# A change to a kernel

A Trainium2 kernel in raw Bass. Each change is traced through the code before it is run; then its result is given, and at the end why.

## The inputs

The reference program's inputs, by name, type and shape:

~~~text
x: float32 [16, 64, 128]
ctx_1024: float32 [16, 64, 128]
L0_xattn_igate_w: float32 [4, 384]
L0_xattn_igate_b: float32 [4]
L0_xattn_fgate_w: float32 [4, 384]
L0_xattn_fgate_b: float32 [4]
L0_xattn_out_w: float32 [128]
L0_ffn_input_ids: int32 [2, 64]
L0_ffn_gate_w: float32 [16, 128]
L0_ffn_gate_b: float32 [16]
L0_ffn_w13: float32 [16, 128, 128]
L0_ffn_w2: float32 [16, 128, 64]
L0_ffn_w13_s: float32 [128, 128]
L0_ffn_w2_s: float32 [128, 64]
L1_xattn_W_q: float32 [128, 128]
L1_xattn_b_q: float32 [128]
L1_xattn_W_k: float32 [128, 128]
L1_xattn_b_k: float32 [128]
L1_xattn_W_v: float32 [128, 128]
L1_xattn_b_v: float32 [128]
L1_xattn_W_o: float32 [128, 128]
L1_xattn_b_o: float32 [128]
L1_ffn_router_w: float32 [8, 128]
L1_ffn_w1: float32 [8, 512, 128]
L1_ffn_w2: float32 [8, 128, 512]
~~~

## The kernel

This version passes the check below. Parts that the changes do not touch are left out, as marked.

~~~python
import math
from contextlib import ExitStack
import concourse.bass as bass
from concourse import mybir
ALU = mybir.AluOpType
ACT = mybir.ActivationFunctionType
# ... lines 7 to 12 stand in the diff
S = 64
NB = 16
NT = NB * S // P
G = 2
TG = NT // G
N = TG * P
NQ = N // 2
NBG = NB // G
H0, D0 = 4, 32
H1, D1 = 16, 8
X0, TOP0 = 16, 4
# ... lines 24 to 29 stand in the diff
VS = 64.0
# ... lines 31 to 35 left out
LOWEST = -1e30
# ... lines 37 to 53 stand in the diff
        ctxT = sb("ctxT", [P, NB * S])
        pk = sb("pk", [P, PACK_W])
        rw = sb("rw", [P, 2 * NQ + H0 * P])
        wq = sb("wq", [P, 4, E])
        cz = sb("cz", [P, S], BF16)
        idh = sb("idh", [P, P], F16)
        idb = sb("idb", [P, P], BF16)
        sel0 = sb("sel0", [P, PAIRS, P], F16)
        def pc(name, rows_=P):
            a, b = PACK[name]
            return pk[0:rows_, a:b]
        ident = pc("ident")
        reset_mul, reset_add = rw[:, 0:NQ], rw[:, NQ:2 * NQ]
        head_sel = rw[:, 2 * NQ:].rearrange("a (h s) -> a h s", h=H0)
# ... lines 68 to 74 stand in the diff
                    cols *= n
                cols = cols * (2 if dt == F16 else 4) // 4
                a = arena[0:shape[0], at[life]:at[life] + cols]
                at[life] += cols
                assert at[life] <= width, (name, at)
                if dt == F16:
                    a = a.bitcast(F16)
                if len(shape) > 2:
                    dims = " ".join(f"d{i}" for i in range(len(shape) - 1))
# ... lines 84 to 91 stand in the diff
        rstd = sb("rstd", [P, NT])
        minus_half = sb("minus_half", [P, 16])
        xn = sb("xn", [P, NT, E])
# ... lines 95 to 124 left out
        khi = xhi = sb("xhi", [P, NB * S], F16)
        klo = xlo = sb("xlo", [P, NB * S], F16)
        kS = sb("kS", [P, 4, NB * S], F16)
        kM = sb("kM", [P, H1, NB * S], F16)
        wqr = sb("wqr", [P, 4, P])
        bks = sb("bks", [P, 1])
# ... lines 131 to 136 stand in the diff
        plo = work(2, [P, 2, H1 * S], F16)
        pT = work(2, [P, 2, 2, H1 * S], F16)
# ... lines 139 to 148 left out
        rt = sb("rt", [P, G, 6, TG, X0])
        top = sb("top", [P, G, TG, 8])
        rsum = sb("rsum", [P, G, TG])
# ... lines 152 to 165 stand in the diff
            rdiff gates z_ready az_ready ez_ready ln_ready c_ready cmax_ready cm_ready en_ready
            cbc stT sttok_ready dpre dexp s0 cmat_ready cTp cT_ready o0 hsq_ready h_var h_ln h_rstd vmean_ready v0_ready v1_copied v1_biased bvs_ready
            fill_chain stat_chain row_chain head_chain route_chain
            logits lexp comb_zero comb_ready combTp combT_ready xhi_ready xlo_ready
# ... lines 170 to 176 stand in the diff
        def chain(eng, own):
            count = [0]
            def link(ins):
                count[0] += 1
                ins.then_inc(own, 1)
                eng.wait_ge(own, count[0])
# ... lines 183 to 189 stand in the diff
        def qbank(c, jj):
# ... lines 191 to 193 left out
        def logit_bank(k, g):
# ... lines 195 to 208 stand in the diff
            return slice(g * TG, (g + 1) * TG)
        @block.sync
        def _(sp):
            sp.dma_start(xr[:, gt(0), :], x_v[:, gt(0), :]).then_inc(in_x[0], 16)
            sp.dma_start(pk[:], pack).then_inc(s["in_pack"], 16)
            sp.dma_start(ctxT[:], ctx_t).then_inc(s["in_ctx"], 16)
            sp.dma_start(wq[:], qkvo).then_inc(s["in_qkvo"], 16)
            sp.dma_start(v0[:], ctx_v).then_inc(s["in_v"], 16)
# ... lines 217 to 243 stand in the diff
        def _(pool):
            fill = chain(pool, s["fill_chain"])
            def rsqrt(l, g):
                pool.wait_ge(s["var_ready"], l * G + g + 1)
                pool.tensor_tensor(rstd[:, gt(g)], ve[:, gt(g)], minus_half[:, 0:TG], ALU.pow).then_inc(s["rstd_ready"], 1)
# ... lines 249 to 294 left out
            pool.tensor_tensor(v1lo[:], v1[:], v1hi[:], ALU.subtract).then_inc(s["v1lo_ready"], 1)
            pool.wait_ge(s["in_qkvo"], 16)
            pool.wait_ge(s["kS_ready"], 16 * 16)
            for j in range(2, PAIRS):
# ... lines 299 to 301 left out
                if j == 7:
                    pool.tensor_scalar(wqr[:].rearrange("p j (r f) -> p j r f", f=32),
                                       wq[:, 0, :].rearrange("p (j f) -> p j f", f=32).unsqueeze(2).to_broadcast([P, 4, 4, 32]),
# ... lines 305 to 335 stand in the diff
            a.dma_start(rw[:], rows).then_inc(s["in_rows"], 16)
            a.dma_start(cz[:], causal).then_inc(s["in_cz"], 16)
            a.dma_start(idh[:], ident_h).then_inc(s["in_idh"], 16)
            a.dma_start(idb[:], ident_b).then_inc(s["in_idh"], 16)
            a.preload_act_table_set("natural_log_exp_and_others")
            def copy_xT(l, g, b):
                a.wait_ge(s["xnT_ready"], l * G + g + 1)
                a.activation(xT[:, tok(g)], bank(b), ACT.Copy).then_inc(s["xT_ready"], 1)
# ... lines 344 to 384 left out
            def split_x(l, k, g, b):
                copy_xT(l, g, b)
                a.wait_ge(s["kS_ready"], 16 * 16)
                a.activation(xhi[:, tok(g)], bank(b), ACT.Copy, scale=XS).then_inc(s["xhi_ready"], 1)
# ... lines 389 to 410 left out
            def silu_step(n, k):
                a.wait_ge(s["mm1"], n + 1)
                a.wait_ge(s["tmul"], reached(n - 1))
                a.activation(act[:, k, :], bank(k), ACT.Silu, scale=1 / (XS * XS)).then_inc(s["silu"], 1)
            def high_step(n, k):
                a.wait_ge(s["hmul"], n + 1)
                a.wait_ge(s["mm2"], reached(n - 1))
                a.activation(hhi[:, k, :], bank(4 + k), ACT.Copy).then_inc(s["hhi_r"], 1)
            def ffn0_step(n, k, last=False):
# ... lines 420 to 435 stand in the diff
                for j in range(2 * jj, 2 * jj + 2):
# ... lines 437 to 439 left out
                query_high(0, jj)
# ... lines 441 to 446 stand in the diff
                a.activation(oT[:], bank(7)[:, 0:P], ACT.Copy).then_inc(s["oT_ready"], 1)
            def exp_scores(t):
                a.wait_ge(s["ssub"], t + 1)
                a.wait_ge(s["pTp"], reached(2 * t - 2))
                a.activation(phi[:, t % 2, :], prob[:, t % 2, :], ACT.Exp, bias=log_ps[:], scale=D1 ** -0.5 / (AS * AS))\
                    .then_inc(s["phi_ready"], 1)
# ... lines 453 to 458 stand in the diff
            def copy_pT(t):
                for part in range(2):
                    a.wait_ge(s["pTp"], 2 * t + part + 1)
                    a.wait_ge(s["av"], reached(t - 1))
                    a.activation(pT[:, t % 2, part, :].bitcast(F32), bank(4 + part), ACT.Copy).then_inc(s["pT_ready"], 1)
            for i in range(NT + 4):
# ... lines 465 to 469 left out
                    copy_pT(i - 2)
# ... lines 471 to 501 stand in the diff
            row = chain(v, s["row_chain"])
            head = chain(v, s["head_chain"])
            route = chain(v, s["route_chain"])
# ... lines 505 to 516 left out
            def ln_apply(l, g):
# ... lines 518 to 520 left out
                for t in range(g * TG, (g + 1) * TG):
                    last = v.tensor_scalar(xn[:, t, :], xr[:, t, :], mv[:, t, 0:1], rstd[:, t:t + 1],
# ... lines 523 to 528 stand in the diff
            for g in range(G):
# ... lines 530 to 532 left out
            v.tensor_tensor(wgc[:], wgv[:, 1, :], wgv[:, 2, :], ALU.add).then_inc(s["wgc_ready"], 1)
            v.tensor_scalar(bks[:], pc("bk"), AS, None, ALU.mult)
            v.tensor_scalar(bqs[:], pc("bq"), AS, None, ALU.mult).then_inc(s["bqs_ready"], 1)
            v.tensor_scalar(owp[:], pc("out_w"), 1.0, None, ALU.add)
            v.tensor_scalar(bvs[:], pc("bv"), VS, None, ALU.mult).then_inc(s["bvs_ready"], 1)
# ... lines 538 to 552 left out
            v.tensor_tensor_scan(cmax, reset_add, crow, 0.0, ALU.add, ALU.max).then_inc(s["cmax_ready"], 1)
# ... lines 554 to 601 left out
            def low_x(l, k, g, b):
                v.wait_ge(s["xhi_ready"], k * G + g + 1)
                v.wait_ge(s["kS_ready"], 16 * 16)
                v.scalar_tensor_tensor(xlo[:, tok(g)], bank(b), XS, xhi[:, tok(g)], ALU.mult, ALU.subtract)\
                    .then_inc(s["xlo_ready"], 1)
# ... lines 607 to 656 left out
            def ffn0_step(n, k, last=False):
                if not last:
                    mul_step(n + 1, (k + 1) % 2)
                low_step(n, k)
                if not last:
                    gate_step(n + 1, (k + 1) % 2)
# ... lines 663 to 683 left out
                stat(v.tensor_tensor(xr[:, gt(g), :], xr[:, gt(g), :], pc("bo").unsqueeze(1).to_broadcast([P, TG, E]), ALU.add))
# ... lines 685 to 724 left out
            def numbers_only(t):
                v.wait_ge(s["min1"], t + 1)
                v.wait_ge(s["oTp"], reached(t - 1))
                v.scalar_tensor_tensor(o1c[:, t % 2, :], o1[:].rearrange("p h d -> p (h d)"), 0.0,
                                       o1n[:].rearrange("p h d -> p (h d)"), ALU.max, ALU.add).then_inc(s["o1_ready"], 1)
# ... lines 730 to 736 stand in the diff
                lv = bank(logit_bank(1, g))[:, 0:TG * X0].rearrange("p (t x) -> p t x", x=X0)[:, :, 0:X1]
                route(v.tensor_copy(r[:, 2], lv))
                for t in range(TG):
                    last = v.max(top[:, g, t, :], r[:, 2, t, :])
                route(last)
# ... lines 742 to 756 stand in the diff
                if 3 <= i < NT + 3:
# ... lines 758 to 781 left out
                    ln_apply(3, 0)
# ... lines 783 to 826 stand in the diff
            def keep_warm(b, count):
# ... lines 828 to 833 left out
            def transpose_norm(l, g, b):
                pe.wait_ge(s["xn_ready"], l * G + g + 1)
                for t in range(TG):
                    last = pe.transpose(bank(b)[:, t * P:(t + 1) * P], xn[:, g * TG + t, :], ident)
                last.then_inc(s["xnT_ready"], 1)
            def gates(g):
                pe.wait_ge(s["wgc_ready"], 1)
                rows = [slice(64 * g + 32 * hf, 64 * g + 32 * (hf + 1)) for hf in range(2)]
                ctx_g, x_g = (m[:, tok(g)].rearrange("p (t f k) -> p f t k", f=2, k=S) for m in (ctxT, xT))
                for i in range(2):
                    for hf in range(2):
                        mm(bank(4 * i + 1)[rows[hf], 0:NQ], wgc[:, 32 * i:32 * (i + 1)], ctx_g[:, hf], start=True, stop=False)
                pe.wait_ge(s["xT_ready"], g + 1)
                for i in range(2):
                    for hf in range(2):
                        last = mm(bank(4 * i + 1)[rows[hf], 0:NQ], wgv[:, 0, 32 * i:32 * (i + 1)], x_g[:, hf],
                                  start=False, stop=True)
                last.then_inc(s["gates"], 1)
# ... lines 852 to 925 left out
            def router(l, k, g, width, name):
                pe.wait_ge(s["xT_ready"], l * G + g + 1)
                for t in range(TG):
                    c = g * N + t * P
                    last = mm(bank(logit_bank(k, g))[:, t * X0:t * X0 + width], xT[:, c:c + P], pc(name), start=True, stop=True)
                last.then_inc(s["logits"], 1)
# ... lines 932 to 1027 left out
            def weighted_values(t):
# ... lines 1029 to 1031 left out
                for c in range(8):
                    o = bank(6)[:, c * 36:(c + 1) * 36]
                    hi, lo = (pT[:, t % 2, part, c * P:(c + 1) * P] for part in range(2))
# ... lines 1035 to 1038 left out
            def transpose_values(t):
                pe.wait_ge(s["o1_ready"], t + 1)
                pe.wait_ge(s["x_att"], reached(t))
                pe.wait_ge(s["qS_ready"], 16)
                pe.transpose(bank(7)[:, 0:P], o1c[:, t % 2, :], ident).then_inc(s["oTp"], 1)
# ... lines 1044 to 1070 stand in the diff
                    scores1(i)
# ... lines 1072 to 1078 left out
                if i >= 4:
# ... lines 1080 to 1089 stand in the diff
                    pe.wait_ge(s["ssub"], NT)
                    transpose_norm(3, 0, 0)
                    router(3, 1, 0, X1, "router_w")
                if i == NT + 1:
# ... lines 1094 to 1118 stand in the diff
    import concourse.bacc as bacc
# ... lines 1120 to 1124 left out
    pack = np.zeros((P, PACK_W), f32)
    def put(name, value):
        a, b = PACK[name]
        pack[:value.shape[0], a:b] = value.reshape(value.shape[0], b - a)
# ... lines 1129 to 1140 left out
    put("bq", np.tile(f["L1_xattn_b_q"].reshape(4, E // 4).T, (4, 1)))
# ... lines 1142 to 1144 left out
    put("bo", np.broadcast_to(f["L1_xattn_b_o"], (P, E)))
# ... lines 1146 to 1151 stand in the diff
    rows[:, NQ:2 * NQ] = np.where(starts, LOWEST, 0.0)
# ... lines 1153 to 1157 left out
    ctx_v = np.zeros((P, NB, 2, 66), f32)
# ... lines 1159 to 1163 left out
    w_first = np.zeros((PAIRS, P, 3 * P), f32)
    w13, w2 = f["L0_ffn_w13"], f["L0_ffn_w2"]
    half = w13.shape[1] // 2
    experts = [(w13[e], w2[e]) for e in range(X0)] + [(f["L0_ffn_w13_s"], f["L0_ffn_w2_s"])]
# ... lines 1168 to 1172 left out
    w_second = np.concatenate([f["L1_ffn_w1"].transpose(0, 2, 1),
                               f["L1_ffn_w2"].transpose(0, 2, 1).reshape(X1, FC, P, E).transpose(0, 2, 1, 3).reshape(X1, P, FC * E)], axis=2)
    qkvo = np.stack([f["L1_xattn_W_q"].T, f["L1_xattn_W_k"].T, f["L1_xattn_W_v"].T, f["L1_xattn_W_o"].T], axis=1)
    causal = np.where(np.arange(S)[None, :] > (np.arange(P) % S)[:, None], LOWEST, 0.0).astype(ml_dtypes.bfloat16)
    sel_first = np.zeros((P, PAIRS, P), np.float16)
# ... lines 1178 to 1191 stand in the diff
    args = {k: nc.dram_tensor(k, v.shape, mybir.dt.from_np(v.dtype), kind="ExternalInput").ap() for k, v in arrays.items()}
    out = nc.dram_tensor("out", (NB * S, E), F32, kind="ExternalOutput").ap()
    build_program(nc, out=out, **args)
    r = run_bass_kernel_spmd(nc, [arrays], core_ids=[0])
    return r.results[0]["out"].reshape(NB, S, E)
~~~

## The check

Each version is built for the chip and then run in the instruction-level simulator with its race detector on. The run must end, and the outputs must be finite and agree with the reference within bounds. A version can fail by a data race, a semaphore race, a deadlock, NaN or inf, wrong values, a read of memory that it has not written, or a refusal by the build. The simulator fills memory that was never written with NaN and refuses most reads of bytes that still belong to an earlier tile.

## Change 1, to the kernel above

~~~diff
--- before.py
+++ after.py
@@ -7,6 +7,7 @@
 F32 = mybir.dt.float32
 F16 = mybir.dt.float16
 BF16 = mybir.dt.bfloat16
+I32 = mybir.dt.int32
 AX_X = mybir.AxisListType.X
 P = 128
 E = 128
@@ -24,6 +25,9 @@
 PAIRS = X0 // 2 + 1
 X1 = 8
 FC = 4
+SLOTS = 15
+ROW = 264
+ORDER = (0, 1, 4, 5, 2, 3, 6, 7)
 XS = 256.0
 HS = 16.0
 AS = 64.0
@@ -37,17 +41,20 @@
 PACK = {}
 _at = 0
 for _name, _w in (("ident", 128), ("wg", 3 * 2 * 32), ("gb", 2), ("headmask", 4), ("bq", 4), ("bk", 1),
-                  ("out_w", 128), ("bv", 128), ("bo", 128), ("gate_b", 16), ("gate_w", 16), ("router_w", 8)):
+                  ("out_w", 128), ("bv", 128), ("bo", 128), ("gate_b", 16), ("gate_w", 16), ("router_w", 8),
+                  ("steps", 4), ("ends", 16), ("ones", 8)):
     PACK[_name] = (_at, _at + _w)
     _at += _w
 PACK_W = _at
-def build_program(nc, x, ctx_t, ctx_v, pack, rows, w_first, w_second, qkvo, causal, ident_h, ident_b, sel_first, sel_second, out):
+def build_program(nc, x, ctx_t, ctx_v, pack, rows, w_first, w_second, qkvo, causal, ident_h, ident_b, sel_first, sums, homes, fill, out):
     with ExitStack() as stack:
         def sb(name, shape, dt=F32):
             return stack.enter_context(nc.sbuf_tensor(name, shape, dt))
         def sem(name):
             return stack.enter_context(nc.semaphore(name))
         ps = stack.enter_context(nc.psum_tensor("ps", [P, 8, 512], F32))
+        slots_x = [nc.dram_tensor(f"slots_x{g}", (SLOTS * P, ROW), F16, kind="Internal").ap() for g in range(G)]
+        slots_y = [nc.dram_tensor(f"slots_y{g}", (2 * N + SLOTS * P, E), F32, kind="Internal").ap() for g in range(G)]
         def bank(n):
             return ps[:, n, :]
         xr = sb("xr", [P, NT, E])
@@ -68,7 +75,7 @@
         wgv = pc("wg").rearrange("p (c m) -> p c m", c=3)
         def shared(name, width):
             arena = sb(name, [P, width])
-            at = [0, 0, 0]
+            at = [0, 0, 0, 0]
             def take(life, shape, dt=F32):
                 cols = 1
                 for n in shape[1:]:
@@ -84,8 +91,8 @@
                     a = a.rearrange(f"p ({dims}) -> p {dims}", **{f"d{i}": n for i, n in enumerate(shape[1:])})
                 return a
             return take
-        kept = shared("keys_or_scores", 8 * NB * S)
-        work = shared("attention_or_experts", 11328)
+        kept = shared("keys_or_scores", 10 * NB * S)
+        work = shared("attention_or_experts", 8064)
         stats = sb("stats", [P, NT, 6])
         mv = sb("mv", [P, NT, 2])
         ve = sb("ve", [P, NT])
@@ -131,6 +138,7 @@
         v1 = sb("v1", [P, NB, 8, 18])
         bqs = sb("bqs", [P, 4])
         qS = kept(1, [P, 4, NB * S], F16)
+        we = kept(1, [P, X1, 2 * FC, 2, P], F16)
         rmax = sb("rmax", [P, 2, H1])
         prob = work(2, [P, 2, H1 * S])
         phi = work(2, [P, 2, H1 * S], F16)
@@ -152,14 +160,35 @@
         rrec = sb("rrec", [P, G, TG])
         combt = sb("combt", [P, G, TG, P], F16)
         combT = sb("combT", [P, G, N], F16)
-        gate1 = sb("gate1", [P, G, TG, X1])
+        tri = sb("tri", [P, 2, P], F16)
+        home = sb("home", [P, 2 * TG, 4], I32)
+        mask = sb("mask", [P, G, (TG + 1) * X1], F16)
+        place_i = sb("place_i", [P, G, TG, 2], I32)
+        owner_i = sb("owner_i", [P, G, 16], I32)
+        gate2 = sb("gate2", [P, G, 2, TG])
+        late = sb("late", [P, 2, 2 * N])
         raw = sb("raw", [P, 2, 2 * N])
         raws = kT
-        wsp = sb("wsp", [P, 2, 2, 2 * N], F16)
+        wsp = sb("wsp", [P, 2, 2, 3 * P], F16)
         act = work(1, [P, 2, N])
         gu = work(1, [P, 2, N])
-        hhi = work(1, [P, 4, N], F16)
-        hlo = work(1, [P, 4, N], F16)
+        hhi = work(1, [P, 2, N], F16)
+        hlo = work(1, [P, 2, N], F16)
+        kept_m = kM[:].rearrange("p h c -> p (h c)")
+        _a, _b, _c = G * TG * 2 * ROW, G * SLOTS * ROW, SLOTS * 2 * P
+        xrow = kept_m[:, 0:_a].rearrange("p (g t k c) -> p g t k c", g=G, t=TG, k=2)
+        xslot = kept_m[:, _a:_a + _b].rearrange("p (g n c) -> p g n c", g=G, n=SLOTS)
+        yrow = work(3, [P, G, SLOTS, E])
+        work(3, [P, 6144 - G * SLOTS * E])
+        xsT = [work(3, [P, SLOTS, 2, P], F16),
+               kept_m[:, _a + _b:_a + _b + _c].rearrange("p (n k c) -> p n k c", n=SLOTS, k=2)]
+        kept_s = kS[:].rearrange("p j c -> p (j c)")
+        ehi = kept_s[:, 0:4 * N].rearrange("p (k c) -> p k c", k=4)
+        elo = kept_s[:, 4 * N:8 * N].rearrange("p (k c) -> p k c", k=4)
+        yback = raw[:].rearrange("p j c -> p (j c)").rearrange("p (g k t c) -> p g k t c", g=G, k=2, t=TG)
+        v1_flat = v1[:].rearrange("p b c d -> p (b c d)")
+        staged = [ctxT[:], rw[:], v1_flat[:, 0:2 * N], v1_flat[:, 2 * N:4 * N], late[:, 0, :], late[:, 1, :], raw[:, 0, :], raw[:, 1, :]]
+        sorted_ = combt[:].rearrange("p g t c -> p (g t c)").bitcast(F32).rearrange("p (g c) -> p g c", g=G)
         names = """in_pack in_ctx in_rows in_v in_cz in_qkvo in_idh in_sel out_done
             ones_set idle_set var_ready rstd_ready xn_ready xnT_ready xT_ready
             wgc_ready ctxm_zero ctxm_ready kproj kT_ready khi_ready klo_ready kS_ready kM_ready kM_late wqr_ready vproj v1_zero v1hi_ready v1lo_ready bqs_ready
@@ -170,7 +199,8 @@
             raws_ready wsp_hi wsp_ready
             mm1 silu cbp tmul hmul hhi_r hlo_r mm2
             qproj qhi_ready qS_ready s1 smax ssub phi_ready sexp plo_ready pTp pT_ready av den1 rec1 mul1 min1 o1_ready oTp oT_ready oproj x_att bn3
-            raws1_ready wsp1_hi wsp1_ready mm1b gelu hhi1 hlo1 mm2b gate1_ready yacc""".split()
+            in_sums in_homes in_fill we_scaled we_hi we_lo homes_ready rows_hi rows_ready mask_ready rank_ready place_ready owner_ready
+            xsTp xsT_ready mm1b gelu hhi1 hlo1 mm2b y_ready summed""".split()
         s = {n: sem(n) for n in names}
         def reached(count):
             return max(count, 0) if type(count) is int else count
@@ -183,7 +213,11 @@
             return link
         in_x = [sem(f"in_x{g}") for g in range(G)]
         raw_ready = [sem(f"raw_ready{p}") for p in range(2)]
-        raw1_ready = [sem(f"raw1_ready{p}") for p in range(2)]
+        in_expert = [sem(f"in_expert{e}") for e in range(X1)]
+        in_slots = [[sem(f"in_slots{g}_{b}") for b in range(4)] for g in range(G)]
+        sent = [sem(f"sent{g}") for g in range(G)]
+        y_sent = [sem(f"y_sent{g}") for g in range(G)]
+        in_back = [sem(f"in_back{g}") for g in range(G)]
         block = stack.enter_context(nc.Block())
         x_v = x.rearrange("(t p) e -> p t e", p=P)
         out_v = out.rearrange("(t p) e -> p t e", p=P)
@@ -195,14 +229,14 @@
             return 7 if k and g else 4 * g + 1
         def gate_bank(k, g):
             return 4 * g + 2 if (k, g) == (1, 0) else 6 + g
-        def place(k, first):
-            if first and k < 16:
-                return k // 4 % 2, k // 8 % 2, k % FC
-            return k // 8 % 2, k // 4 % 2, k % FC
-        def before(q, first):
-            if first and q < 4:
-                return q if q % 2 else 0
-            return reached(q - 1)
+        def batch(b):
+            return range(4 * b, min(4 * b + 4, SLOTS))
+        def expert_half(e, q):
+            return we[:, e, q * FC:(q + 1) * FC, :, :], staged[e][:, q * N:(q + 1) * N].rearrange("p (c m) -> p c m", m=P)
+        def rank_at(g):
+            return bank((1, 7)[g])[:, 256:256 + (TG + 1) * X1]
+        def up_bank(n):
+            return bank((2, 3, 4, 0)[n % 4])
         def tok(g):
             return slice(g * N, (g + 1) * N)
         def gt(g):
@@ -217,27 +251,55 @@
             sp.dma_start(sel0[:], sel_first).then_inc(s["in_sel"], 16)
             for j in range(2):
                 sp.dma_start(raw[:, j, 0:3 * P], w_first[j, :, :]).then_inc(raw_ready[j], 16)
+            sp.dma_start(tri[:], sums).then_inc(s["in_sums"], 16)
+            sp.dma_start(home[:], homes).then_inc(s["in_homes"], 16)
+            def load_expert(e):
+                sp.dma_start(staged[e], w_second[e, :, :]).then_inc(in_expert[e], 16)
             sp.wait_ge(s["khi_ready"], 1)
             sp.wait_ge(s["klo_ready"], 1)
             for quad in range(4):
                 for j in range(4):
                     sp.dma_start(kS[quad * 32:(quad + 1) * 32, j, :], (khi, klo)[quad % 2][j * 32:(j + 1) * 32, :])\
                         .then_inc(s["kS_ready"], 16)
+            for e in (4, 5):
+                load_expert(e)
+            sp.wait_ge(s["ctxm_ready"], H0)
+            sp.wait_ge(s["vproj"], 4)
+            load_expert(0)
+            sp.wait_ge(s["cmax_ready"], 1)
+            sp.wait_ge(s["cbc"], G)
+            load_expert(1)
             with sp.Fori(1, PAIRS // 2) as i:
                 for p in range(2):
                     sp.wait_ge(s["wsp_ready"], i * 4 + 2 * (p - 1))
                     sp.dma_start(raw[:, p, 0:3 * P], w_first[bass.ds(i * 2 + p, 1), :, :]).then_inc(raw_ready[p], 16)
             sp.wait_ge(s["wsp_ready"], 2 * (PAIRS - 2))
             sp.dma_start(raw[:, 0, 0:3 * P], w_first[PAIRS - 1, :, :]).then_inc(raw_ready[0], 16)
+            sp.wait_ge(s["v1hi_ready"], 1)
+            sp.wait_ge(s["v1lo_ready"], 1)
+            for e in (2, 3):
+                load_expert(e)
+            for g in range(G):
+                sp.dma_start(slots_x[g], fill).then_inc(s["in_fill"], 16)
             sp.wait_ge(s["wsp_ready"], 2 * PAIRS)
-            for e in range(2):
-                sp.dma_start(raw[:, e, :], w_second[e, :, :]).then_inc(raw1_ready[e], 16)
-            with sp.Fori(1, X1 // 2) as i:
-                for p in range(2):
-                    sp.wait_ge(s["wsp1_ready"], i * 4 + 2 * (p - 1))
-                    sp.dma_start(raw[:, p, :], w_second[bass.ds(i * 2 + p, 1), :, :]).then_inc(raw1_ready[p], 16)
-            for g in range(G):
-                sp.wait_ge(s["yacc"], 2 * X1 - 1 + g)
+            for e in (6, 7):
+                load_expert(e)
+            def load_slots(g):
+                sp.wait_ge(sent[g], 16 * 2 * TG)
+                for b in range(4):
+                    n = batch(b)
+                    sp.dma_start(xslot[:, g, n.start:n.stop, :],
+                                 slots_x[g].rearrange("(n p) c -> p n c", p=P)[:, n.start:n.stop, :]).then_inc(in_slots[g][b], 16)
+            def load_results(g):
+                sp.wait_ge(s["we_lo"], X1)
+                sp.wait_ge(y_sent[g], 16 * SLOTS)
+                sp.dma_start(yback[:, g].rearrange("p k t c -> p (k t) c"),
+                             slots_y[g][0:2 * N, :].rearrange("(n p) c -> p n c", p=P)).then_inc(in_back[g], 16)
+            for g in range(G):
+                load_slots(g)
+            for g in range(G):
+                load_results(g)
+                sp.wait_ge(s["summed"], g + 1)
                 sp.dma_start(out_v[:, gt(g), :], xr[:, gt(g), :]).then_inc(s["out_done"], 16)
             sp.wait_ge(s["out_done"], 16 * G)
         @block.gpsimd
@@ -305,31 +367,47 @@
                                        AS, 1.0, ALU.mult, ALU.mult).then_inc(s["wqr_ready"], 1)
             for g in range(G):
                 rsqrt(2, g)
-            def split_expert(e, p, arrivals):
-                pool.wait_ge(raw1_ready[p], arrivals)
+            def low_expert(i):
+                e = ORDER[i]
+                pool.wait_ge(s["we_hi"], 2 * i + 2)
                 for q in range(2):
-                    c = slice(q * N, (q + 1) * N)
-                    n = 2 * e + q
-                    pool.wait_ge(s["wsp1_ready"], n)
-                    pool.tensor_scalar(raws[:, c], raw[:, p, c], XS, 1.0, ALU.mult, ALU.mult).then_inc(s["raws1_ready"], 1)
-                    pool.wait_ge((s["mm1b"], s["mm2b"])[q], 12 if e == 2 else reached(8 * e - 8))
-                    pool.tensor_scalar(wsp[:, p, 0, c], raw[:, p, c], XS, 1.0, ALU.mult, ALU.mult).then_inc(s["wsp1_hi"], 1)
-                    pool.wait_ge(s["raws1_ready"], n + 1)
-                    pool.wait_ge(s["wsp1_hi"], n + 1)
-                    pool.tensor_tensor(wsp[:, p, 1, c], raws[:, c], wsp[:, p, 0, c], ALU.subtract).then_inc(s["wsp1_ready"], 1)
+                    w, r = expert_half(e, q)
+                    last = pool.tensor_tensor(w[:, :, 1, :], r, w[:, :, 0, :], ALU.subtract)
+                last.then_inc(s["we_lo"], 1)
             pool.wait_ge(s["mm2"], 2 * PAIRS)
             pool.wait_ge(s["xn_ready"], 3 * G)
-            split_expert(0, 0, 16)
-            split_expert(1, 1, 16)
+            for i in range(4):
+                low_expert(i)
             for t in range(NT):
                 pool.wait_ge(s["sexp"], t + 1)
                 pool.wait_ge(s["pTp"], reached(2 * t - 2))
                 pool.tensor_tensor(plo[:, t % 2, :], prob[:, t % 2, :], phi[:, t % 2, :], ALU.subtract).then_inc(s["plo_ready"], 1)
+                if t < 2:
+                    low_expert(4 + t)
                 if t == NT - 2:
                     rsqrt(3, 0)
+            for i in range(6, X1):
+                low_expert(i)
+            def send_rows(g):
+                pool.wait_ge(s["in_fill"], 16 * G)
+                pool.wait_ge(s["rows_hi"], g + 1)
+                pool.wait_ge(s["rows_ready"], g + 1)
+                pool.wait_ge(s["place_ready"], g + 1)
+                for t in range(TG):
+                    for k in range(2):
+                        pool.indirect_dma_start(slots_x[g], bass.IndirectOffsetOnAxis(place_i[:, g, t, k:k + 1], 0),
+                                                xrow[:, g, t, k, :], None).then_inc(sent[g], 16)
+            def send_result(g, n):
+                pool.wait_ge(in_slots[g][n // 4], 16)
+                pool.wait_ge(s["y_ready"], SLOTS * g + n + 1)
+                pool.indirect_dma_start(slots_y[g], bass.IndirectOffsetOnAxis(xslot[:, g, n, 2 * P:2 * P + 2].bitcast(I32), 0),
+                                        yrow[:, g, n, :], None).then_inc(y_sent[g], 16)
+            send_rows(0)
             rsqrt(3, 1)
-            for e in range(2, X1):
-                split_expert(e, e % 2, 16 * (e // 2 + 1))
+            send_rows(1)
+            for g in range(G):
+                for n in range(SLOTS):
+                    send_result(g, n)
         @block.scalar
         def _(a):
             a.dma_start(xr[:, gt(1), :], x_v[:, gt(1), :]).then_inc(in_x[1], 16)
@@ -420,16 +498,28 @@
                 if not last:
                     silu_step(n + 1, (k + 1) % 2)
                 high_step(n, k)
+            def scale_expert(i, q):
+                e = ORDER[i]
+                r = staged[e][:, q * N:(q + 1) * N]
+                a.wait_ge(in_expert[e], 16)
+                a.activation(r, r, ACT.Copy, scale=XS).then_inc(s["we_scaled"], 1)
+            def high_expert(i, q):
+                a.wait_ge(s["we_scaled"], 2 * i + q + 1)
+                w, r = expert_half(ORDER[i], q)
+                a.activation(w[:, :, 0, :], r, ACT.Copy).then_inc(s["we_hi"], 1)
+            def split_expert(i):
+                for q in range(2):
+                    scale_expert(i, q)
+                for q in range(2):
+                    high_expert(i, q)
             silu_step(0, 0)
-            for n in range(4):
-                ffn0_step(n, n % 2)
-            with a.Fori(4, 4 * (PAIRS // 2), 4) as n:
-                for k in range(4):
-                    ffn0_step(n + k, k % 2)
-            n0 = 2 * (PAIRS - 1)
-            ffn0_step(n0, 0)
-            ffn0_step(n0 + 1, 1, last=True)
+            for n in range(2 * PAIRS):
+                ffn0_step(n, n % 2, last=(n == 2 * PAIRS - 1))
+                if n < 16:
+                    (scale_expert if n % 4 < 2 else high_expert)(n // 4, n % 2)
             a.preload_act_table_set("exp_and_others")
+            for i in range(4, 6):
+                split_expert(i)
             copy_xT(2, 0, 7)
             def query_high(c, jj):
                 a.wait_ge(s["qproj"], 2 * c + jj + 1)
@@ -441,6 +531,7 @@
             copy_xT(2, 1, 6)
             for jj in range(2):
                 query_high(1, jj)
+            split_expert(6)
             def copy_oT(t):
                 a.wait_ge(s["oTp"], t + 1)
                 a.wait_ge(s["oproj"], reached(t))
@@ -453,6 +544,11 @@
                 a.wait_ge(s["phi_ready"], t + 1)
                 a.activation(prob[:, t % 2, :], prob[:, t % 2, :], ACT.Exp, bias=log_ps[:], scale=D1 ** -0.5 / (AS * AS))\
                     .then_inc(s["sexp"], 1)
+            def rows_high(g):
+                a.wait_ge(s["xn_ready"], 3 * G + g + 1)
+                a.wait_ge(s["s1"], NT)
+                a.activation(xrow[:, g, :, :, 0:P], xn[:, gt(g), :].unsqueeze(2).to_broadcast([P, TG, 2, P]), ACT.Copy, scale=XS)\
+                    .then_inc(s["rows_hi"], 1)
             def gate_tanh(g):
                 a.wait_ge(s["rdiff"], g + 1)
                 a.activation(rt[:, g, 1, :, 0:X1], rt[:, g, 0, :, 0:X1], ACT.Tanh).then_inc(s["lexp"], 1)
@@ -471,31 +567,39 @@
                 if i < NT:
                     exp_scores(i)
                 if i == NT:
-                    split_x(3, 1, 0, 0)
+                    rows_high(0)
+                    copy_xT(3, 0, 0)
                 if i == NT + 1:
                     a.preload_act_table_set("gelu_and_others")
+                    split_expert(7)
                     gate_tanh(0)
-            def gelu_step(n, k):
+            def copy_slots(g, b):
+                a.wait_ge(s["xsTp"], 4 * g + b + 1)
+                n = batch(b)
+                a.activation(xsT[g][:, n.start:n.stop, :, :].rearrange("p n k c -> p (n k c)"),
+                             bank(6 + b % 2)[:, 0:len(n) * P].bitcast(F16), ACT.Copy).then_inc(s["xsT_ready"], 1)
+            def gelu_step(n):
                 a.wait_ge(s["mm1b"], n + 1)
-                a.activation(bank(k % 4), bank(k % 4), ACT.Gelu, scale=1 / (XS * XS)).then_inc(s["gelu"], 1)
-            def high1_step(n, k):
+                a.activation(up_bank(n), up_bank(n), ACT.Gelu, scale=1 / (XS * XS)).then_inc(s["gelu"], 1)
+            def high1_step(n):
                 a.wait_ge(s["gelu"], n + 1)
                 a.wait_ge(s["mm2b"], reached(n - 3))
-                a.activation(hhi[:, k % 4, :], bank(k % 4), ACT.Copy, scale=HS).then_inc(s["hhi1"], 1)
-            def expert_pair(base, first=False, last=False):
-                for k in range(16):
-                    if first and k == 1:
-                        split_x(3, 1, 1, 5)
-                    if first and k == 4:
-                        gate_tanh(1)
-                    if not (last and k == 15):
-                        gelu_step(base + (k + 1), k + 1)
-                    high1_step(base + k, k)
-            gelu_step(0, 0)
-            expert_pair(0, first=True)
-            with a.Fori(1, 3) as i:
-                expert_pair(i * 16)
-            expert_pair(48, last=True)
+                a.activation(ehi[:, n % 4, :], up_bank(n), ACT.Copy, scale=HS).then_inc(s["hhi1"], 1)
+            rows_high(1)
+            copy_xT(3, 1, 0)
+            for b in range(2):
+                copy_slots(0, b)
+            gelu_step(0)
+            for n in range(G * SLOTS):
+                if n + 1 < G * SLOTS:
+                    gelu_step(n + 1)
+                high1_step(n)
+                if n == 0:
+                    gate_tanh(1)
+                if n in (2, 6):
+                    copy_slots(0, n // 4 + 2)
+                if n in (SLOTS - 4, SLOTS - 2, SLOTS + 2, SLOTS + 6):
+                    copy_slots(1, {SLOTS - 4: 0, SLOTS - 2: 1, SLOTS + 2: 2, SLOTS + 6: 3}[n])
         @block.vector
         def _(v):
             stat = chain(v, s["stat_chain"])
@@ -523,6 +627,7 @@
                                            ALU.subtract, ALU.mult)
                 last.then_inc(s["xn_ready"], 1)
             v.memset(idle[:], 0.0).then_inc(s["idle_set"], 1)
+            v.memset(mask[:], 0.0)
             stat(v.memset(v1[:], 0.0))
             v.memset(v1[0:S, :, :, 8:9], VS)
             v.memset(v1[S:P, :, :, 17:18], VS).then_inc(s["v1_zero"], 1)
@@ -730,7 +835,19 @@
             def add_attention(t):
                 v.wait_ge(s["oproj"], t + 1)
                 v.tensor_tensor(xr[:, t, :], xr[:, t, :], bank(7)[:, P:2 * P], ALU.add).then_inc(s["x_att"], 1)
-            def route1_first(g):
+            def row_homes():
+                v.wait_ge(s["in_homes"], 16)
+                v.wait_ge(s["s1"], NT)
+                for g in range(G):
+                    last = v.tensor_copy(xrow[:, g, :, :, 2 * P:ROW].bitcast(I32), home[:].rearrange("p (t k) c -> p t k c", k=2))
+                last.then_inc(s["homes_ready"], 1)
+            def rows_low(g):
+                v.wait_ge(s["rows_hi"], g + 1)
+                for k in range(2):
+                    last = v.scalar_tensor_tensor(xrow[:, g, :, k, P:2 * P], xn[:, gt(g), :], XS, xrow[:, g, :, k, 0:P],
+                                                  ALU.mult, ALU.subtract)
+                last.then_inc(s["rows_ready"], 1)
+            def choose(g):
                 v.wait_ge(s["logits"], G + g + 1)
                 v.wait_ge(s["combTp"], G)
                 r = rt[:, g, :, :, 0:X1]
@@ -742,15 +859,51 @@
                 route(v.tensor_tensor(rsum[:, g, :].unsqueeze(2), top[:, g, :, 0:1], top[:, g, :, 1:2], ALU.add))
                 v.scalar_tensor_tensor(r[:, 0], rsum[:, g, :].unsqueeze(2).to_broadcast([P, TG, X1]), -0.5, r[:, 2],
                                        ALU.mult, ALU.add).then_inc(s["rdiff"], 1)
-            def route1_second(g):
-                r = rt[:, g, :, :, 0:X1]
                 route(v.memset(top[:, g, :, 2:], 3 * LOWEST))
                 for t in range(TG):
                     last = v.match_replace(r[:, 3, t, :], top[:, g, t, :], r[:, 2, t, :], LOWEST)
                 route(last)
+                v.tensor_scalar(mask[:, g, 0:TG * X1].rearrange("p (t x) -> p t x", x=X1), r[:, 3], LOWEST / 2, None, ALU.is_lt)\
+                    .then_inc(s["mask_ready"], 1)
                 route(v.tensor_scalar(r[:, 4], r[:, 3], LOWEST / 2, 0.5 / (XS * HS), ALU.is_lt, ALU.mult))
+            def place(g):
+                r = rt[:, g, :, :, 0:X1]
+                at = sorted_[:, g, :]
+                full = at[:, 0:32].rearrange("p (x m) -> p x m", m=4)
+                tiles, ends, base = at[:, 32:40], at[:, 40:48], at[:, 48:56]
+                slot = at[:, 64:96].rearrange("p (t x) -> p t x", x=X1)
+                mine = at[:, 96:128].rearrange("p (t x) -> p t x", x=X1)
+                past = at[:, 128:256].rearrange("p (n x) -> p n x", x=X1)
+                v.wait_ge(s["rank_ready"], g + 1)
+                ranks = rank_at(g)
+                rank, total = ranks[:, 0:TG * X1].rearrange("p (t x) -> p t x", x=X1), ranks[:, TG * X1:]
+                route(v.tensor_tensor(full, total.unsqueeze(2).to_broadcast([P, X1, 4]), pc("steps").unsqueeze(1).to_broadcast([P, X1, 4]),
+                                      ALU.is_gt))
+                route(v.tensor_reduce(tiles, full, AX_X, ALU.add))
+                route(v.tensor_tensor_scan(ends, pc("ones"), tiles, 0.0, ALU.mult, ALU.add))
+                route(v.tensor_tensor(base, ends, tiles, ALU.subtract))
+                route(v.scalar_tensor_tensor(slot, base.unsqueeze(1).to_broadcast([P, TG, X1]), float(P), rank, ALU.mult, ALU.add))
+                v.wait_ge(s["mask_ready"], g + 1)
+                route(v.tensor_tensor(mine, slot, mask[:, g, 0:TG * X1].rearrange("p (t x) -> p t x", x=X1), ALU.mult))
+                for t in range(TG):
+                    last = v.max(top[:, g, t, :], mine[:, t, :])
+                route(last)
+                v.tensor_scalar(place_i[:, g], top[:, g, :, 0:2], -1.0, None, ALU.add).then_inc(s["place_ready"], 1)
+                route(v.tensor_tensor(past, ends.unsqueeze(1).to_broadcast([P, 16, X1]), pc("ends").unsqueeze(2).to_broadcast([P, 16, X1]),
+                                      ALU.is_le))
+                own = rt[:, g, 5, 0, :]
+                route(v.tensor_reduce(own, past, AX_X, ALU.add))
+                v.tensor_scalar(owner_i[:, g, :], own, X1 - 1.0, None, ALU.min).then_inc(s["owner_ready"], 1)
+            def gates(g):
+                r = rt[:, g, :, :, 0:X1]
+                mine = sorted_[:, g, 96:128].rearrange("p (t x) -> p t x", x=X1)
                 v.wait_ge(s["lexp"], G + g + 1)
-                v.scalar_tensor_tensor(gate1[:, g], r[:, 1], 1.0, r[:, 4], ALU.add, ALU.mult).then_inc(s["gate1_ready"], 1)
+                route(v.scalar_tensor_tensor(r[:, 1], r[:, 1], 1.0, r[:, 4], ALU.add, ALU.mult))
+                route(v.tensor_tensor(r[:, 0], mine, top[:, g, :, 0:1].to_broadcast([P, TG, X1]), ALU.is_equal))
+                route(v.tensor_tensor(r[:, 0], r[:, 0], r[:, 1], ALU.mult))
+                route(v.tensor_reduce(gate2[:, g, 0, :], r[:, 0], AX_X, ALU.add))
+                route(v.tensor_reduce(gate2[:, g, 1, :], r[:, 1], AX_X, ALU.add))
+                route(v.tensor_tensor(gate2[:, g, 1, :], gate2[:, g, 1, :], gate2[:, g, 0, :], ALU.subtract))
             for i in range(NT + 4):
                 if i < NT:
                     largest(i)
@@ -783,44 +936,49 @@
                 if 3 <= i < NT + 3:
                     numbers_only(i - 3)
                 if i == NT:
-                    low_x(3, 1, 0, 0)
+                    row_homes()
+                    rows_low(0)
                 if i == NT + 1:
-                    route1_first(0)
-                    route1_second(0)
+                    choose(0)
+                if i == NT + 2:
+                    place(0)
             v.wait_ge(s["bn3"], NT)
             ln_variance(3, 1)
+            gates(0)
             ln_apply(3, 1)
-            def low1_step(n, k):
+            rows_low(1)
+            choose(1)
+            def low1_step(n):
                 v.wait_ge(s["hhi1"], n + 1)
                 v.wait_ge(s["mm2b"], reached(n - 3))
-                v.scalar_tensor_tensor(hlo[:, k % 4, :], bank(k % 4), HS, hhi[:, k % 4, :], ALU.mult, ALU.subtract)\
+                v.scalar_tensor_tensor(elo[:, n % 4, :], up_bank(n), HS, ehi[:, n % 4, :], ALU.mult, ALU.subtract)\
                     .then_inc(s["hlo1"], 1)
-            def add_expert(n, q, g, e):
+            def result_row(n):
                 v.wait_ge(s["mm2b"], n + 1)
-                v.wait_ge(s["gate1_ready"], g + 1)
-                v.wait_ge(s["yacc"], reached(q))
-                for t in range(TG):
-                    c = gate1[:, g, t, e:e + 1] if type(e) is int else gate1[:, g, t, bass.ds(e, 1)]
-                    x_t = xr[:, g * TG + t, :]
-                    last = v.scalar_tensor_tensor(x_t, bank(4 + g)[:, t * P:(t + 1) * P], c, x_t, ALU.mult, ALU.add)
-                last.then_inc(s["yacc"], 1)
-            def ffn1_expert_pair(base, q0, e, first=False):
-                for k in range(16):
-                    low1_step(base + k, k)
-                    if k % FC == 0 and not (first and k == 0):
-                        q = k // FC - 1
-                        p, g, _ = place(FC * q + 3, first) if q >= 0 else (-1, 1, 3)
-                        add_expert(base + (FC * q + 3), q0 + q, g, e + p)
-                    if first and k == 1:
-                        low_x(3, 1, 1, 5)
-                    if first and k == 3:
-                        route1_first(1)
-                        route1_second(1)
-            ffn1_expert_pair(0, 0, 0, first=True)
-            with v.Fori(1, 3) as i:
-                ffn1_expert_pair(i * 16, i * 4, i * 2)
-            ffn1_expert_pair(48, 12, X1 - 2)
-            add_expert(63, 15, 1, X1 - 1)
+                o = bank(5)[:, (n % 2) * 2 * P:(n % 2 + 1) * 2 * P]
+                v.tensor_reduce(yrow[:, n // SLOTS, n % SLOTS, :], o.rearrange("p (k m) -> p m k", k=2), AX_X, ALU.add)\
+                    .then_inc(s["y_ready"], 1)
+            def add_results(g):
+                v.wait_ge(in_back[g], 16)
+                for k in range(2):
+                    for t in range(TG):
+                        x_t = xr[:, g * TG + t, :]
+                        last = v.scalar_tensor_tensor(x_t, yback[:, g, k, t, :], gate2[:, g, k, t:t + 1], x_t, ALU.mult, ALU.add)
+                    if k == 0:
+                        route(last)
+                last.then_inc(s["summed"], 1)
+            for n in range(G * SLOTS):
+                if n == 2:
+                    place(1)
+                low1_step(n)
+                if n:
+                    result_row(n - 1)
+                if n == 4:
+                    gates(1)
+                if n == SLOTS + 11:
+                    add_results(0)
+            result_row(G * SLOTS - 1)
+            add_results(1)
         @block.tensor
         def _(pe):
             mm = pe.matmul
@@ -1044,27 +1202,53 @@
             def output_product(t):
                 pe.wait_ge(s["oT_ready"], t + 1)
                 mm(bank(7)[:, P:2 * P], oT[:], wq[:, 3, :], start=True, stop=True).then_inc(s["oproj"], 1)
-            def up1(n, e, q, k, first=False):
-                p, g, c = place(k, first)
-                pe.wait_ge(s["wsp1_ready"], 2 * (e + p) + 1)
+            def ranks(g):
+                pe.wait_ge(s["in_sums"], 16)
+                pe.wait_ge(s["mask_ready"], g + 1)
+                o = rank_at(g)
+                mm(o, tri[:, 0, :], mask[:, g, :], start=True, stop=False, skip_group_check=True)
+                for t in range(1, TG):
+                    mm(o[:, t * X1:TG * X1], tri[:, 1, :], mask[:, g, 0:(TG - t) * X1], start=False, stop=False, skip_group_check=True)
+                for t in range(TG):
+                    last = mm(o[:, TG * X1:], tri[:, 1, :], mask[:, g, t * X1:(t + 1) * X1], start=False, stop=(t == TG - 1),
+                              skip_group_check=True)
+                last.then_inc(s["rank_ready"], 1)
+            def owners(g):
+                pe.wait_ge(s["owner_ready"], g + 1)
+                _, found = nc.values_load_multi_w_load_instructions(
+                    owner_i[0:1, g, 0:SLOTS], engines=(mybir.EngineType.PE,), min_val=0, max_val=X1 - 1,
+                    skip_runtime_bounds_check_because="VectorE clamps the count of experts that end before a slot to the last expert")
+                return found
+            def transpose_slots(g, b):
+                pe.wait_ge(in_slots[g][b], 16)
+                pe.wait_ge(s["xsT_ready"], reached(4 * g + b - 1))
+                for i, n in enumerate(batch(b)):
+                    for k in range(2):
+                        c = (2 * i + k) * S
+                        last = pe.transpose(bank(6 + b % 2)[:, c:c + S].bitcast(F16), xslot[:, g, n, k * P:(k + 1) * P], idh[:])
+                last.then_inc(s["xsTp"], 1)
+            def weights(e, c, k):
+                return we[:, bass.ds(e, 1), c, k, :].rearrange("p a m -> p (a m)")
+            def up1(n, e):
+                g, i = n // SLOTS, n % SLOTS
+                pe.wait_ge(s["xsT_ready"], 4 * g + i // 4 + 1)
                 pe.wait_ge(s["hlo1"], reached(n - 3))
-                cs = slice(c * P, (c + 1) * P)
-                mm(bank(k % 4), wsp[:, p, 0, cs], xhi[:, tok(g)], start=True, stop=False)
-                mm(bank(k % 4), wsp[:, p, 0, cs], xlo[:, tok(g)], start=False, stop=False)
-                mm(bank(k % 4), wsp[:, p, 1, cs], xhi[:, tok(g)], start=False, stop=True).then_inc(s["mm1b"], 1)
-            def down1(n, e, q, k, first=False):
-                p, g, c = place(k, first)
-                cs = slice(N + c * P, N + (c + 1) * P)
-                pe.wait_ge(s["wsp1_ready"], 2 * (e + p) + 2)
+                for c in range(FC):
+                    o = up_bank(n)[:, c * P:(c + 1) * P]
+                    hi = weights(e, c, 0)
+                    mm(o, hi, xsT[g][:, i, 0, :], start=True, stop=False)
+                    mm(o, hi, xsT[g][:, i, 1, :], start=False, stop=False)
+                    last = mm(o, weights(e, c, 1), xsT[g][:, i, 0, :], start=False, stop=True)
+                last.then_inc(s["mm1b"], 1)
+            def down1(n, e):
                 pe.wait_ge(s["hlo1"], n + 1)
-                if c == 0:
-                    pe.wait_ge(s["yacc"], before(q, first))
-                for t in range(TG):
-                    ts = slice(t * P, (t + 1) * P)
-                    o = bank(4 + g)[:, ts]
-                    mm(o, hhi[:, k % 4, ts], wsp[:, p, 0, cs], start=(c == 0 and t == 0), stop=False, skip_group_check=True)
-                    mm(o, hhi[:, k % 4, ts], wsp[:, p, 1, cs], start=False, stop=False, skip_group_check=True)
-                    last = mm(o, hlo[:, k % 4, ts], wsp[:, p, 0, cs], start=False, stop=(c == FC - 1), skip_group_check=True)
+                pe.wait_ge(s["y_ready"], reached(n - 1))
+                o = bank(5)[:, (n % 2) * 2 * P:(n % 2 + 1) * 2 * P]
+                for c in range(FC):
+                    cs = slice(c * P, (c + 1) * P)
+                    both = we[:, bass.ds(e, 1), FC + c, :, :].rearrange("p a k m -> p (a k m)")
+                    mm(o, ehi[:, n % 4, cs], both, start=(c == 0), stop=False, skip_group_check=True)
+                    last = mm(o[:, 0:P], elo[:, n % 4, cs], weights(e, FC + c, 0), start=False, stop=(c == FC - 1), skip_group_check=True)
                 last.then_inc(s["mm2b"], 1)
             for i in range(NT + 4):
                 if i < NT:
@@ -1080,10 +1264,8 @@
                     transpose_values(i - 4)
                 if 2 <= i < NT + 2:
                     transpose_weights(i - 2)
-                if i == NT + 3:
-                    pe.wait_ge(s["xlo_ready"], G + 1)
-                    pe.wait_ge(s["xhi_ready"], G + 1)
-                    up1(0, 0, 0, 0, first=True)
+                if i == NT + 2:
+                    ranks(0)
                 if i >= 4:
                     output_product(i - 4)
                 if i == NT:
@@ -1094,25 +1276,28 @@
                     keep_warm(3, 16)
                 if i == NT + 2:
                     keep_warm(3, 8)
-            def expert_pair(e, first=False, last=False):
-                for k in range(16):
-                    if first and k == 0:
-                        pe.wait_ge(s["x_att"], NT)
-                        transpose_norm(3, 1, 5)
-                    if first and k == 1:
-                        router(3, 1, 1, X1, "router_w")
-                    if first and k == 5:
-                        pe.wait_ge(s["xlo_ready"], 2 * G)
-                    ahead = k + 3
-                    if not (last and ahead >= 16):
-                        up1(8 * e + ahead, e + 2 * (ahead // 16), 2 * e + ahead // 4, ahead, first)
-                    down1(8 * e + k, e, 2 * e + k // 4, k, first)
-            up1(1, 0, 0, 1, first=True)
-            up1(2, 0, 0, 2, first=True)
-            expert_pair(0, first=True)
-            with pe.Fori(1, X1 // 2 - 1) as i:
-                expert_pair(i * 2)
-            expert_pair(X1 - 2, last=True)
+            pe.wait_ge(s["x_att"], NT)
+            transpose_norm(3, 1, 0)
+            router(3, 1, 1, X1, "router_w")
+            owner = list(owners(0))
+            for b in range(2):
+                transpose_slots(0, b)
+            pe.wait_ge(s["we_lo"], X1)
+            for n in range(3):
+                up1(n, owner[n])
+            for n in range(G * SLOTS):
+                if n in (2, 6):
+                    transpose_slots(0, n // 4 + 2)
+                if n == SLOTS - 4:
+                    owner += owners(1)
+                    transpose_slots(1, 0)
+                if n in (SLOTS - 2, SLOTS + 2, SLOTS + 6):
+                    transpose_slots(1, {SLOTS - 2: 1, SLOTS + 2: 2, SLOTS + 6: 3}[n])
+                if n + 3 < G * SLOTS:
+                    up1(n + 3, owner[n + 3])
+                down1(n, owner[n])
+                if n == 0:
+                    ranks(1)
 def kernel(**inputs):
     import numpy as np
     import ml_dtypes
@@ -1146,6 +1331,9 @@
     put("gate_b", np.broadcast_to(f["L0_ffn_gate_b"], (P, X0)))
     put("gate_w", f["L0_ffn_gate_w"].T)
     put("router_w", f["L1_ffn_router_w"].T)
+    put("steps", np.broadcast_to(np.arange(4) * P, (P, 4)).astype(f32))
+    put("ends", np.broadcast_to(np.arange(16), (P, 16)).astype(f32))
+    put("ones", np.ones((P, 8), f32))
     rows = np.zeros((P, 2 * NQ + H0 * P), f32)
     starts = (np.arange(NQ) % S) == 0
     rows[:, 0:NQ] = ~starts
@@ -1178,14 +1366,16 @@
     for e in range(X0 + 1):
         for r in (e, 32 + e):
             sel_first[r, e // 2, (e % 2) * half:(e % 2 + 1) * half] = 1.0
-    sel_second = np.zeros((P, X1, P), np.float16)
-    for e in range(X1):
-        sel_second[[e, 32 + e], e, :] = 1.0
+    sums = np.stack([np.triu(np.ones((P, P))), np.ones((P, P))], axis=1).astype(np.float16)
+    homes = np.zeros((P, TG, 2, 4), np.int32)
+    homes[:, :, :, 0] = np.arange(P)[:, None, None] + P * np.arange(TG)[None, :, None] + N * np.arange(2)[None, None, :]
+    spare = np.zeros((SLOTS * P, ROW // 2), np.int32)
+    spare[:, P] = 2 * N + np.arange(SLOTS * P)
     arrays = {
         "x": x, "ctx_t": ctx.reshape(NB * S, E).T, "ctx_v": ctx_v, "pack": pack, "rows": rows, "w_first": w_first,
         "w_second": w_second, "qkvo": qkvo, "causal": causal, "ident_h": np.eye(P, dtype=np.float16),
         "ident_b": np.eye(P, dtype=ml_dtypes.bfloat16),
-        "sel_first": sel_first, "sel_second": sel_second,
+        "sel_first": sel_first, "sums": sums, "homes": homes.reshape(P, 2 * TG, 4), "fill": spare.view(np.float16),
     }
     arrays = {k: np.ascontiguousarray(v) for k, v in arrays.items()}
     nc = bacc.Bacc("TRN2", target_bir_lowering=False, num_devices=1)
~~~

### Trace

1. The diff, in order.
- Constants: `SLOTS = 15`, `ROW = 264`, `ORDER`; `PACK` gains `steps`, `ends`, `ones`.
- DRAM `slots_x`, `slots_y`. `kept` grows to 10240 columns, `work` shrinks to 8064; `we`, life-3 views, views over kM, kS, raw, v1 and combt.
- Semaphores `in_expert`, `in_slots`, `sent`, `y_sent`, `in_back` and others; `wsp1_*` and `yacc` leave.
- Helpers `rank_at` (banks 1 and 7, columns 256 to 295) and `up_bank` (2, 3, 4, 0).
- SP: expert loads, fills, slot and result loads. Pool: low halves, row and result scatters.
- ACT: expert scaling, `rows_high`, `copy_slots` (banks 6, 7), `gelu_step`.
- DVE: `row_homes`, `rows_low`, `choose`, `place`, `gates`, `result_row` (bank 5), `add_results`.
- PE: `ranks`, `owners`, `transpose_slots`, `up1`, `down1`.
- Host: `sums`, `homes`, `fill`.

2. Sizes, with N = 512, TG = 4. `we` is 8·8·2·128 = 16384 F16, or 8192 columns; qS takes 2048, so life 1 of `kept` is exactly 10240. Life 3 of `work` is 3840 + 2304 + 1920 = 8064. Over kM, 4224 + 7920 + 3840 = 15984 of 16384. kS holds 2·2048 = 4096. `yback` is 2·2·4·128 = 2048, the size of raw. All fit. Life 0 of `work` stands in left-out lines, so its fit under 8064 cannot be formed.

3. Slot arithmetic. A group has 512 tokens with two choices, 1024 rows over 8 experts. The sum of the rounded-up tiles is at most 8 + 7 = 15 = `SLOTS`, and one expert has at most 512 rows, so four `steps` (0, 128, 256, 384) suffice. `tri[:, 0]` as upper-triangular lhsT gives an inclusive prefix; the tile shifts add earlier tiles; `place_i` subtracts 1. Indices run from 0 to 1919. The total columns are started by the zeroed last 8 columns of `mask`, which `v.memset(mask[:], 0.0)` wrote. The values are sound.

4. Are the row homes written before the scatter? `send_rows` waits on `rows_hi`, `rows_ready` and `place_ready`, not on `homes_ready`. `row_homes` runs on DVE before `rows_low`, whose last instruction increments `rows_ready`. The Trainium skill calls the VectorE queue strict FIFO, so that later instruction's increment follows the home copies. kM itself is guarded by `wait_ge(s["s1"], NT)`, with the producer of s1 left out.

5. DMA counts. `sent[g]` gets 8 scatters of 16, and SP waits for 128. Each `in_slots[g][b]` and `in_expert[e]` has a single DMA. `y_sent[g]` waits for all 240. `in_fill` waits for both. No partial count is used. The reuse of raw by `yback` waits for `we_lo` 8, after the last Pool read of raw.

6. Is bank 0 free for `up1(3)`? `copy_xT(3, 1, 0)` reads it, and `router(3, 1, 1, ...)` on PE waits for that xT_ready before any `up1`. This one is ordered.

7. Bank 7 next. `logit_bank(1, 1)` returns 7, so the second router writes bank 7 columns 0 to 31, read by DVE `choose(1)` through `route(v.tensor_copy(r[:, 2], lv))`. PE then runs `owners(0)` (owner_ready 1), `transpose_slots(0, 0)` into bank 6, and `transpose_slots(0, 1)` into `bank(6 + b % 2)` = 7, columns 0 to 511. Is the logit read finished by then? The waits are `in_slots[0][1]` ≥ 16 and xsT_ready ≥ reached(0) = 0. The slot load hangs on `sent[0]`, on `place_ready` 1, hence on `place(0)`, issued on DVE before `choose(1)`. `owner_ready` 1 also comes from `place(0)`. None of these follows the `choose(1)` copy. The PE write and the DVE read of the same bytes are unordered: a write-after-read race that could also destroy the logits.

8. `ranks(1)` writes bank 7 columns 256 to 295 at n = 0. Might `copy_slots(0, 1)` still be reading? `down1(0)` waits hlo1 ≥ 1, which needs hhi1 1 from ACT, issued after both copies in ACT's FIFO. That closes. The read in `place(1)` comes before `low1_step(2)`; `transpose_slots(0, 3)` at n = 6 follows `down1(5)`, which waits hlo1 ≥ 6. That closes too.

9. Bank 5. `down1(n)` writes half n % 2 of bank 5 and waits `hlo1` ≥ n + 1 and `y_ready` ≥ n − 1. DVE runs `low1_step(n)` and then `result_row(n - 1)`, which reads the other half after mm2b ≥ n.
- n = 0: nothing is being read.
- n = 1: `low1_step(1)` raises hlo1 to 2, releasing `down1(1)` with y_ready ≥ 0. DVE then reads columns 0 to 255 in `result_row(0)` while PE writes 256 to 511.
- n = 15: `down1(15)` needs y_ready ≥ 14, rows 0 to 13 done; `result_row(14)` starts on the same release.
- n = 29: y_ready ≥ 28, while `result_row(28)` is unfinished.

Are disjoint columns enough? Both cover 128 partitions of one 2 KiB bank. The Trainium skill, on PSUM, says a TensorE write with a VectorE read in one bank and quadrant raises PSUM_COLLISION even for disjoint columns, and that guarding must be by bank. No wait keeps them apart on trips 1 to 29.

10. Accumulation in that bank: `start=(c == 0)` clears bits only, and the other half's sum is finished (mm2b), so its data survives. `both` is 256 columns at M = 128, and the later matmul adds into the first 128. The numbers would be right apart from the collision.

11. Progress. Pool's `low_expert(7)` needs we_hi 16 from ACT at i = NT + 1, before ACT needs any slot. PE reaches `router(3, 1)` from `rsqrt(3, 1)`, which Pool issues after `send_rows(0)`; that needs only `place(0)`, itself fed by `ranks(0)`. DVE's `add_results(0)` at n = 26 needs results for n ≤ 14 only. No cycle appears.

12. Weighing. The bank 5 conflict arises on each of trips 1 to 29, since one DVE increment releases PE's write just before DVE's own read; the bank 7 write-after-read comes earlier in the program and nothing orders it. Both are unordered accesses in PSUM. The unseen space in `work` is the remaining doubt. The forecast is a data race or bank conflict.

Verdict before the run: it fails with a data race (chance of passing: 12 in 100).

### Result

The version failed with a data race.

~~~text
PsumBankConflict: PSUM bank conflict (core 0): DVE READ(ps) and the earlier PE WRITE(ps) both use PSUM bank 7, partitions 0-31, and nothing orders them: the earlier instruction is PE instruction #1061 and engine DVE is only synchronized with PE instructions through #1045.
Prior Instruction I-3303 :  PE Matmult out=[dt.float16@ps_set+8064:[[8192, 128], [1, 128]]] in=[dt.float16@idh_set:[[128, 128], [1, 128]], dt.float16@kM_set+6200:[[16384, 128], [1, 128]]] start_tensor_calc=True stop_tensor_calc=True is_transpose=True tile_size=(128, 128) tile_position=(0, 0)  update:S[xsTp]++1
Current Instruction I-1845 : DVE TensorCopy wait:S[combTp]>=2 out=[dt.float32@rt_set+512:[[768, 128], [16, 4], [1, 8]]] in=[dt.float32@ps_set+3584:[[4096, 128], [16, 4], [1, 8]]]  update:S[route_chain]++1
~~~

## Trying a fix

Step 7 found this fault: PE instruction #1061 is a transpose into `ps_set+8064`, bank 7, and the DVE copy at `ps_set+3584` is the logit read of `choose(1)`, synchronized with PE only through #1045. Step 9 names the same slip in bank 5, which `down1` and `result_row` share. A wait and a second result bank are needed.

~~~diff
--- before.py
+++ after.py
@@ -236,4 +236,6 @@
         def rank_at(g):
             return bank((1, 7)[g])[:, 256:256 + (TG + 1) * X1]
+        def down_bank(n):
+            return bank((5, 1)[n % 2])[:, 0:2 * P]
         def up_bank(n):
             return bank((2, 3, 4, 0)[n % 4])
@@ -956,5 +958,5 @@
             def result_row(n):
                 v.wait_ge(s["mm2b"], n + 1)
-                o = bank(5)[:, (n % 2) * 2 * P:(n % 2 + 1) * 2 * P]
+                o = down_bank(n)
                 v.tensor_reduce(yrow[:, n // SLOTS, n % SLOTS, :], o.rearrange("p (k m) -> p m k", k=2), AX_X, ALU.add)\
                     .then_inc(s["y_ready"], 1)
@@ -1244,5 +1246,5 @@
                 pe.wait_ge(s["hlo1"], n + 1)
                 pe.wait_ge(s["y_ready"], reached(n - 1))
-                o = bank(5)[:, (n % 2) * 2 * P:(n % 2 + 1) * 2 * P]
+                o = down_bank(n)
                 for c in range(FC):
                     cs = slice(c * P, (c + 1) * P)
@@ -1281,4 +1283,5 @@
             router(3, 1, 1, X1, "router_w")
             owner = list(owners(0))
+            pe.wait_ge(s["mask_ready"], G)
             for b in range(2):
                 transpose_slots(0, b)
~~~

`mask_ready` reaches 2 only after the logit copy of `choose(1)`, which needs nothing that PE issues after the new wait, so no cycle arises. Bank 1 is free once `owner_ready` 1 shows `place(0)` finished. With results alternating between banks 5 and 1, `y_ready` ≥ n − 1 clears the bank that `down1(n)` reuses. The remaining risk is a fault beyond this point, in the indirect scatters or the expert arithmetic, that the first stop hid. Chance of passing: 66 in 100.

The patched version passed the check.

The run confirms that the wait and the second result bank together clear the check. It does not show that the second result bank is needed, and the patched version was not run on a chip. That bank 1 has no other user left when `down1` takes it rests in part on left-out lines; the passing run agrees with it. The patch cures the fault: the logit copy now precedes the transpose. It gives up overlap between `choose(1)` and the first slot transposes. The new wait also holds `transpose_slots(0, 0)`, whose bank 6 needs no such order. By the printed code it could stand between the two calls instead, which was not run.

## Why change 1 failed

The rule is that two engines that use one PSUM bank in the same 32-partition quadrant need an order, even on different columns. It comes from the Trainium skill, on PSUM, which gives PSUM_COLLISION with wrong read data where the accesses overlap on a chip. The first transpose of the same call covers columns 0 to 63, so it also overwrites the logits if it lands before the copy. Before the change, the printed expert steps left bank 7 alone after the second router, and `yacc` guarded whole result banks, 4 and 5, one for each group.

The trace in hindsight. The forecast was right. Step 7 decided it. Its "columns 0 to 31" for the second router is false: `t * X0:t * X0 + width` with X0 = 16 and width 8 lies within columns 0 to 55. The transposes cover columns 0 to 511, so the overlap stands.

Step 11 is false where it says that `send_rows(0)` "needs only `place(0)`": it also waits for `in_fill` 32, `rows_hi` 1 and `rows_ready` 1. These waits close no cycle, and the patched version ran to its end.

Step 9's bank 5 conflict follows from the code, but no message names it. The patched version lacks it, because `down_bank` puts neighbouring results in different banks.

Step 2's doubt about the left-out life 0 of `work` is settled: the build went through.

To carry over. When a change gives a PSUM bank a new writer, list the remaining reads and writes of that bank by other engines in the quadrants it writes. Follow the writer's waits back to see whether one of them lies after the last such access that must come first, not merely after an earlier stage or group.
